# A change to a kernel

A Trainium2 kernel in raw Bass. Each change is traced through the code before it is run; then its result is given, and at the end why.

## The inputs

From the reference program:

~~~python
kernel_name = 'mk_decoder_postln_d1_seqx_r4_be1f2b'
~~~

The reference program's inputs, by name, type and shape:

~~~text
x: float32 [16, 128, 256]
ctx_1024: float32 [16, 128, 256]
L0_attn_Wq: float32 [256, 256]
L0_attn_bq: float32 [256]
L0_attn_Wk: float32 [256, 256]
L0_attn_bk: float32 [256]
L0_attn_Wv: float32 [256, 256]
L0_attn_bv: float32 [256]
L0_attn_Wo: float32 [256, 256]
L0_attn_bo: float32 [256]
L0_attn_ln_g: float32 [256]
L0_attn_ln_b: float32 [256]
L0_xattn_Wq: float32 [256, 256]
L0_xattn_bq: float32 [256]
L0_xattn_Wk: float32 [256, 256]
L0_xattn_bk: float32 [256]
L0_xattn_Wv: float32 [256, 256]
L0_xattn_bv: float32 [256]
L0_xattn_Wo: float32 [256, 256]
L0_xattn_bo: float32 [256]
L0_ffn_wg1: float32 [256, 64]
L0_ffn_bg1: float32 [64]
L0_ffn_wg2: float32 [64, 8]
L0_ffn_w_in: float32 [8, 256, 512]
L0_ffn_w_out: float32 [8, 512, 256]
~~~

## The kernel

This version passes the check below. Parts that the changes do not touch are left out, as marked.

~~~python
from contextlib import ExitStack
import numpy as np
import concourse.bass as bass
from concourse import mybir
f32 = mybir.dt.float32
f16 = mybir.dt.float16
bf16 = mybir.dt.bfloat16
ACT = mybir.ActivationFunctionType
ALU = mybir.AluOpType
AX = mybir.AxisListType
NB, S, D = 16, 128, 256
NH, DH = 16, 16
NE, HID, G = 8, 512, 64
P = 128
KC = D // P
HC = HID // P
# ... lines 17 to 29 stand in the diff
FO, FQ2, FO2, NFL = 0, 256, 512, 768
SO, SK2, SO2 = 768, 1280, 1792
RQV, RO, RV2, RO2, NROW = 0, 512, 768, 1024, 1280
VK, VK2, VQ2, VG, VB, NVEC = 0, 2, 4, 6, 8, 10
def decoder_layer(nc, x, ctx, wpack, rows, vecs, wg1, bg1, wg2, w_in, w_out, out):
    x2d = nc.dram_tensor("x2d", (2 * NB * S + SPARE, D), f32).ap()
    parts = nc.dram_tensor("parts", (2 * NB * S + SPARE, D), f32).ap()
    es = ExitStack()
    with es:
        def sb(name, shape, dt=f32):
            return es.enter_context(nc.sbuf_tensor(name, shape, dt))
        def pair(name, shape, dt=f32):
            return [sb(f"{name}{i}", shape, dt) for i in range(2)]
        def sem(name):
            return es.enter_context(nc.semaphore(name))
        ident = sb("ident", [P, P])
# ... lines 46 to 52 left out
        neghalf = sb("neghalf", [P, NB])
# ... lines 54 to 60 left out
        scratch = sb("scratch", [P, 4096])
# ... lines 62 to 65 left out
        XB = pair("XB", [P, D])
        QV = pair("QV", [P, 2 * D])
        qmax = pair("qmax", [P, NH])
        QS = pair("QS", [P, D])
# ... lines 70 to 77 left out
        QKT = pair("QKT", [P, 2 * KC, P])
        ST = pair("ST", [P, KC, P])
        OT = pair("OT", [P, KC, P])
        bst = [pair(f"bst{n}_", [P, 6]) for n in range(3)]
        mv = [pair(f"mv{n}_", [P, 2]) for n in range(3)]
        veps = [pair(f"veps{n}_", [P, 1]) for n in range(3)]
        rstd = [pair(f"rstd{n}_", [P, 1]) for n in range(3)]
        R = pair("R", [P, 2, D])
# ... lines 86 to 90 left out
        QM = pair("QM", [P, KC, 2, P])
        NM = pair("NM", [P, 4, 32], bf16)
        MT = pair("MT", [P, P], bf16)
        EW = sb("EW", [P, NE, 2, 2048], f16)
        EX = [EW[:, 6 + p, :, :].rearrange("q l n -> q (l n)").bitcast(f32)
# ... lines 96 to 100 left out
        X2 = pair("X2", [P, D])
        X2T = pair("X2T", [P, KC, P])
        rows_all = sb("rows_all", [P, NB, D])
        x_v = x.rearrange("(i p) s d -> i p s d", p=2)
        ctx_v = ctx.rearrange("(i p) s d -> i p s d", p=2)
        rows_v = rows_all[:].rearrange("q (i p) d -> q i p d", p=2)
        spare_v = x2d[2 * NB * S:2 * NB * S + SPARE].rearrange("(i p f s) d -> i p s f d", p=2, f=MAXC // NB, s=S)
        x2d_v = [x2d[k * NB * S:(k + 1) * NB * S].rearrange("(i p s) d -> i p s d", p=2, s=S) for k in range(2)]
        wg1_f = sb("wg1_f", [P, KC, G])
        bg1_c = sb("bg1_c", [G, 1])
        wg2_f = sb("wg2_f", [G, NE])
        GG = scratch[0:G, 0:NB * P]
        GG_v = GG.rearrange("g (i p t) -> g i p t", p=2, t=P)
# ... lines 114 to 118 left out
        PR = sb("PR", [P, NB, NE])
        lower = sb("lower", [P, NE, NE])
        number = sb("number", [P, 2, NB], mybir.dt.int32)
# ... lines 122 to 129 stand in the diff
        ones = sb("ones", [P, P], f16)
        blank = sb("blank", [P, D])
        top = sb("top", [P, 2, NB])
# ... lines 133 to 136 left out
        selh = sb("selh", [P, NB + 1, NE], f16)
        counts = sb("counts", [P, NE])
        over = sb("over", [P, NE, NB])
# ... lines 140 to 142 left out
        end = sb("end", [P, NE])
        SL = sb("SL", [P, NB, NE])
        spick = sb("spick", [P, 2, NB, NE])
        slot_f = sb("slot_f", [P, 2, NB])
# ... lines 147 to 175 stand in the diff
        fve = sb("fve", [P, NB])
        frs = sb("frs", [P, NB])
        bank = [es.enter_context(nc.psum_tensor(f"bank{i}", [P, 512], f32)) for i in range(8)]
        def chunks(t, n, w=P):
            return t[:, 0:n * w].rearrange("p (c w) -> p c w", c=n)
# ... lines 181 to 183 left out
        s_cst, s_cstb = sem("s_cst"), sem("s_cstb")
# ... lines 185 to 198 left out
        s_ve = [sem(f"s_ve{n}") for n in range(3)]
# ... lines 200 to 207 left out
        s_x2st = [sem(f"s_x2st{p}") for p in range(2)]
        s_gg, s_l_ps, s_lsb = sem("s_gg"), sem("s_l_ps"), sem("s_lsb")
        s_gh, s_gcp = sem("s_gh"), sem("s_gcp")
# ... lines 211 to 229 stand in the diff
        def past(row, back):
            return not isinstance(row, int) or row >= back
        def split3(pe, dst, a_h, a_l, b_h, b_l, n=KC):
            for c in range(n):
# ... lines 234 to 241 stand in the diff
            def iteration(half, odd, live):
                for step, lag in steps:
                    if lag in live:
                        at = odd - lag
                        emit(step, 2 * half + at, at % 2, half + at // 2)
            def peeled(i):
                iteration(i // 2, i % 2, [lag for lag in range(last + 1) if 0 <= i - lag < NB])
            for i in range(8):
                peeled(i)
            with eng.Fori(4, NB // 2) as half:
# ... lines 252 to 257 left out
        def _(sp):
            sp.dma_start(vec[:], vecs).then_inc(s_vec_ld, 16)
            sp.dma_start(stage[:, :, 0:512], wpack[:, :, 0:512]).then_inc(s_w_ld[0], 16)
            def load(half, p):
                sp.dma_start(XC[p][:, 0:KC, :].rearrange("p k d -> p (k d)"), x_v[half, p]).then_inc(s_xld[p], 16)
                sp.dma_start(XC[p][:, KC:2 * KC, :].rearrange("p k d -> p (k d)"), ctx_v[half, p]).then_inc(s_cld[p], 16)
            load(0, 0)
            sp.dma_start(stage[:, :, CK:CK + D], wpack[:, :, CK:CK + D]).then_inc(s_w_ld[1], 16)
            sp.dma_start(rowb[:], rows.partition_broadcast(P)).then_inc(s_rows_ld, 16)
            load(0, 1)
            sp.dma_start(wf[:, :, FO:FO + 2 * D], wpack[:, :, SO:SO + 2 * D]).then_inc(s_wo_ld, 16)
            sp.dma_start(stage[:, :, CK2:CK2 + 2 * D], wpack[:, :, SK2:SK2 + 2 * D]).then_inc(s_w_ld[2], 16)
            sp.dma_start(wf[:, :, FO2:FO2 + D], wpack[:, :, SO2:SO2 + D]).then_inc(s_wo2_ld, 16)
            sp.dma_start(bv2[:], rows[RV2:RV2 + D].rearrange("(k p) -> p k", p=P), allow_slow_non_contiguous=True).then_inc(s_bv2_ld, 16)
            sp.dma_start(wg1_f[:], wg1).then_inc(s_g_ld, 16)
            sp.dma_start(bg1_c[:], bg1).then_inc(s_g_ld, 16)
            sp.dma_start(wg2_f[:], wg2).then_inc(s_g_ld, 16)
            sp.wait_ge(s_blank, 2)
            def expert_part(e, p, piece):
                sp.wait_ge(s_ewl, piece - 1)
                sp.dma_start(EWF[p].rearrange("p (k n) -> p k n", k=(KC, HC)[p]), (w_in, w_out)[p][e])\
                  .then_inc(s_ewld[p], 16)
            def emit(step, b, p, half):
                if step == "load" and past(b, 2):
                    sp.wait_ge(s_xcT, b - 1)
                    sp.wait_ge(s_xb, b - 1)
                    load(half, p)
                if step == "weights" and past(b, 4):
                    if past(b, 6):
                        sp.wait_ge(s_ewl, b - 5)
                    else:
                        sp.wait_ge(s_wsp_l, KC * 3)
                    sp.dma_start(EWF[p].rearrange("p (k n) -> p k n", k=(KC, HC)[p]), (w_in, w_out)[p][half - 2])\
                      .then_inc(s_ewld[p], 16)
                if step == "keep":
                    sp.wait_ge(s_x2, b + 1)
                    sp.dma_start(spare_v[half, p], blank[:].unsqueeze(1).to_broadcast([P, MAXC // NB, D])).then_inc(s_spare, 16)
                    sp.dma_start(x2d_v[0][half, p], X2[p][:]).then_inc(s_x2st[p], 16)
                    sp.dma_start(x2d_v[1][half, p], X2[p][:]).then_inc(s_x2st[p], 16)
# ... lines 297 to 317 stand in the diff
                             rows_all[:, GT * g:GT * g + GT, :]).then_inc(s_outs, 16)
            sp.wait_ge(s_outs, 16 * (NB // GT))
        @block.gpsimd
        def _(pool):
            pool.memset(ident[:], 0.0).then_inc(s_cst, 1)
            pool.memset(identb[:], 0.0).then_inc(s_cst, 1)
            pool.memset(blockmask[:], 1.0).then_inc(s_cst, 1)
            pool.memset(pick[:], 0.0).then_inc(s_cst, 1)
            pool.memset(neghalf[:], -0.5).then_inc(s_cst, 1)
            pool.memset(mean[:], 1.0 / D).then_inc(s_cst, 1)
            pool.memset(onesq[:], 0.0).then_inc(s_cst, 1)
            for p in range(2):
                pool.memset(NM[p][:], 0.0).then_inc(s_cst, 1)
                pool.memset(V2[p][:], 0.0).then_inc(s_cst, 1)
            pool.wait_ge(s_cst, 11)
# ... lines 333 to 336 left out
            pool.affine_select(out=bm, in_=bm, compare_op=ALU.is_ge, fill=0.0, base=0,
                               pattern=[[-DH, 8], [0, DH]], channel_multiplier=1).then_inc(s_cstb, 1)
# ... lines 339 to 341 left out
            pool.affine_select(out=bm, in_=bm, compare_op=ALU.is_ge, fill=0.0, base=DH - 1,
                               pattern=[[DH, 8], [0, DH]], channel_multiplier=-1).then_inc(s_cstb, 1)
            for q in range(4):
                pool.affine_select(out=pick[:], in_=pick[:], compare_op=ALU.not_equal, fill=1.0, base=-32 * q,
                                   pattern=[[-1, 4], [0, P]], channel_multiplier=1).then_inc(s_cstb, 1)
                pool.wait_ge(s_cstb, 7 + q)
            pool.memset(lower[:], 1.0).then_inc(s_cst, 1)
            pool.memset(before[:], 1.0).then_inc(s_cst, 1)
            pool.memset(ones[:], 1.0).then_inc(s_cst, 1)
            pool.memset(selh[:], 0.0).then_inc(s_blank, 1)
# ... lines 352 to 358 stand in the diff
                               pattern=[[1, P]], channel_multiplier=-1).then_inc(s_cstb, 1)
            pool.affine_select(out=lower[:], in_=lower[:], compare_op=ALU.is_ge, fill=0.0, base=-1,
                               pattern=[[1, NE], [-1, NE]], channel_multiplier=0).then_inc(s_cstb, 1)
            def power(n, p, b):
                pool.wait_ge(s_ve[n], b + 1)
                pool.tensor_tensor(rstd[n][p][:], veps[n][p][:], neghalf[:, 0:1], ALU.pow).then_inc(s_rs[n], 1)
            def norm(n, p, b, src, dst, signal):
# ... lines 366 to 368 left out
                pool.tensor_scalar(dst, src, mv[n][p][:, 0:1], rstd[n][p][:], ALU.subtract, ALU.mult).then_inc(signal, 1)
            def emit(step, b, p, half):
# ... lines 371 to 405 left out
                if step == "nr":
                    pool.wait_ge(s_cstb, 6)
                    pool.wait_ge(s_nt, b + 1)
                    pool.tensor_scalar(NT[p][:, 1, :, :], NT[p][:, 1, :, :], -1.0, 2.0, ALU.mult, ALU.add).then_inc(s_two, 1)
                    pool.wait_ge(s_two, b + 1)
                    pool.tensor_tensor(O2T[p], O2T[p], NT[p][:, 1, :, :], ALU.mult).then_inc(s_o2T, 1)
                if step == "n2":
                    if past(b, 2):
                        pool.wait_ge(s_x2T, b - 1)
                        pool.wait_ge(s_x2st[p], 16 * b - 16 * p)
# ... lines 416 to 456 stand in the diff
            def weights_high(q):
                cols = (slice(0, 512), slice(512, 768), slice(768, 1280))[q]
                act.wait_ge(s_w_ld[q], 16)
                act.activation(wh[:, :, cols], stage[:, :, cols], ACT.Copy, scale=PSCALE).then_inc(s_wsp_h, 1)
            weights_high(0)
            def gate_hidden(g):
# ... lines 463 to 469 stand in the diff
                if step == "XCTh":
                    act.wait_ge(s_xcT, b + 1)
                    if past(b, 2):
# ... lines 473 to 475 left out
                    copy(XCTh[p][:], chunks(bank[B_XC], 2 * KC), s_xcTh)
                    if isinstance(b, int) and b == 0:
                        weights_high(1)
                        weights_high(2)
                if step == "ke":
# ... lines 481 to 484 left out
                    for c in range(KC):
                        act.activation(KE[p][:, c, :], bank[B_KK][:, c * P:(c + 1) * P], ACT.Exp,
                                       bias=knb[p][:, c:c + 1], scale=1.0 / PSCALE,
# ... lines 488 to 508 left out
                if step == "K2":
# ... lines 510 to 512 left out
                    for c in range(KC):
                        act.activation(K2[p][:, c, :], bank[B_KV][:, c * P:(c + 1) * P], ACT.Identity,
                                       bias=vec[:, VK2 + c:VK2 + c + 1], scale=1.0 / PSCALE).then_inc(s_k2, 1)
# ... lines 516 to 521 left out
                if step == "QM0":
# ... lines 523 to 525 left out
                    for q in range(2):
                        act.activation(QM[p][:, 0, q, :], bank[B_Q2][:, 0:P], ACT.Identity,
                                       bias=bq2m[:, q, 0:1], scale=mask2[:, q:q + 1]).then_inc(s_qm0, 1)
# ... lines 529 to 556 left out
                if step == "gcp":
                    act.wait_ge(s_gh, b + 1)
                    copy(GG_v[:, half, p, :], bank[B_GH][0:G, 0:P], s_gcp)
                if step == "ewh" and past(b, 4):
                    act.wait_ge(s_ewld[p], 8 * b - 16 - 8 * p)
                    act.activation(EW_v[:, half - 2, 0, p, :], EWF[p], ACT.Copy, scale=WSCALE).then_inc(s_ewh, 1)
# ... lines 563 to 566 left out
            act.activation(LE[:], L[:], ACT.Exp).then_inc(s_lsb, 1)
            act.wait_ge(s_pv, 4 * NB)
            for piece in range(12, 2 * NE):
# ... lines 570 to 613 stand in the diff
                act.activation(rows_all[:, b, :], rows_all[:, b, :], ACT.Identity, scale=frs[:, b:b + 1],
                               bias=fnm[:, b:b + 1]).then_inc(s_fy, 1)
        @block.vector
        def _(dve):
            chain = [0]
            def small(op):
                chain[0] += 1
                op.then_inc(s_prep, 1)
                dve.wait_ge(s_prep, chain[0])
# ... lines 623 to 642 left out
            def constants():
                dve.wait_ge(s_cstb, 12)
                small(dve.tensor_copy(number_f[:], number[:]))
                small(dve.tensor_copy(along[:], along_i[:]))
                small(dve.tensor_copy(spare_f[:], spare_i[:]))
                small(dve.tensor_copy(down8[:], down8_i[:]))
            def stats(n, p, b, src):
                if past(b, 2):
                    dve.wait_ge((s_rs[0], s_x1, s_x2)[n], b - 1)
                dve.bn_stats(bst[n][p][:], src).then_inc(s_bs[n], 1)
                dve.wait_ge(s_cstb, 6)
# ... lines 654 to 660 stand in the diff
                    dve.wait_ge(s_xcTh, b + 1)
                    dve.tensor_tensor(XCTl[p][:], chunks(bank[B_XC], 2 * KC), XCTh[p][:], ALU.subtract).then_inc(s_xcTl, 1)
                    if first:
                        weights_low(1)
                if step == "qvsb":
# ... lines 666 to 671 left out
                    dve.scalar_tensor_tensor(QV[p][:], bank[B_QV][:, :], 1.0 / PSCALE, rowb[:, RQV:RQV + 2 * D],
                                             ALU.mult, ALU.add).then_inc(s_qv_sb, 1)
# ... lines 674 to 798 left out
            small(dve.tensor_tensor(over[:], counts[:].unsqueeze(2).to_broadcast([P, NE, NB]),
                                    along[:, 0:NB].unsqueeze(1).to_broadcast([P, NE, NB]), ALU.is_gt))
            small(dve.tensor_reduce(ntile[:], over[:], AX.X, ALU.add))
            small(dve.tensor_tensor(ahead[:], lower[:], ntile[:].unsqueeze(1).to_broadcast([P, NE, NE]), ALU.mult))
            small(dve.tensor_reduce(start[:], ahead[:], AX.X, ALU.add))
            small(dve.scalar_tensor_tensor(SL[:], start[:].unsqueeze(1).to_broadcast([P, NB, NE]), float(TW), place,
                                           ALU.mult, ALU.add))
            for k in range(2):
                small(dve.tensor_tensor(spick[:, k, :, :], sel[:, k, :, :], SL[:], ALU.mult))
                small(dve.tensor_reduce(slot_f[:, k, :], spick[:, k, :, :], AX.X, ALU.add))
            small(dve.tensor_scalar(column[:], slot_f[:], 1.0 / P, -(P - 1) / 2 / P, ALU.mult, ALU.add))
            small(dve.tensor_scalar(column[:], column[:], MAGIC, None, ALU.add))
            small(dve.tensor_scalar(column[:], column[:], MAGIC, None, ALU.subtract))
            dve.scalar_tensor_tensor(place_in[:], column[:], -float(P), slot_f[:], ALU.mult, ALU.add).then_inc(s_slot, 1)
            small(dve.scalar_tensor_tensor(shift[:], number_f[:], -float(2 * NB * S), slot_f[:], ALU.add, ALU.subtract))
            dve.wait_ge(s_slot, 1)
            small(dve.tensor_scalar(top[:], top[:], 1.0 / WSCALE, None, ALU.mult))
            dve.wait_ge(s_ao2, NB)
            dve.wait_ge(s_gg, 4)
            dve.wait_ge(s_l_ps, 4)
            for g in range(4):
                rows = slice(4 * g, 4 * g + 4)
                for k in range(2):
                    dve.tensor_tensor(HOT[k][:, rows, :], along[:].unsqueeze(1).to_broadcast([P, 4, P]),
# ... lines 823 to 841 stand in the diff
            for piece in range(12, 2 * NE):
                e, p = piece // 2, piece % 2
# ... lines 844 to 894 stand in the diff
        @block.tensor
        def _(pe):
            def w(t, col, width):
                return lambda c: t[:, c, col:col + width]
            def feature_major(dst, col, th, tl):
                for f in range(KC):
                    last = split3(pe, dst[:, f * P:(f + 1) * P],
                                  w(wh, col + f * P, P), w(wl, col + f * P, P),
                                  lambda c: th[:, c, :], lambda c: tl[:, c, :])
                return last
# ... lines 905 to 907 left out
            def full(dst, a, b):
                for c in range(KC):
                    last = pe.matmul(dst, a(c), b(c), start=(c == 0), stop=(c == KC - 1))
                return last
            def turn(dst, src, n):
                for c in range(n):
                    last = pe.transpose(dst[:, c * P:(c + 1) * P], src(c), ident[:])
                return last
# ... lines 916 to 921 left out
            def gate_logits(g):
                pe.wait_ge(s_gg, g + 1)
                for b in range(4 * g, 4 * g + 4):
                    last = pe.matmul(bank[B_PV][:, b * NE:(b + 1) * NE], GG[:, b * P:(b + 1) * P], wg2_f[:],
# ... lines 926 to 929 left out
            def emit(step, b, p, half):
# ... lines 931 to 993 left out
                if step == "st":
# ... lines 995 to 999 left out
                    for c in range(KC):
                        last = pe.matmul(bank[B_ST][:, c * P:(c + 1) * P], QKT[p][:, KC + c, :],
# ... lines 1002 to 1050 left out
                if step == "nat":
# ... lines 1052 to 1064 left out
                    for j in range(4):
                        for u in range(4):
                            last = pe.matmul(bank[NAT_BANK[u]][:, j * P:(j + 1) * P], QM[p][rows32(u), j // 2, j % 2, :],
# ... lines 1068 to 1080 left out
                if step == "sc":
# ... lines 1082 to 1098 left out
                    for c in range(KC):
                        for u in range(4):
                            last = pe.matmul(bank[SC_BANK[u]][:, 2 * c * P:2 * (c + 1) * P], K2[p][rows32(u), c, :],
# ... lines 1102 to 1105 left out
                if step == "pv":
# ... lines 1107 to 1117 left out
                    for q in range(2):
                        for u in range(4):
                            last = pe.matmul(bank[B_PV][rows32(u), D:2 * D], onesq[:, q, :], EX[p][:, u, q:4:2, :],
# ... lines 1121 to 1154 left out
            for b in range(NB):
                dst = bank[5][:, (b + 1) * NE:(NB + 1) * NE].rearrange("p (r e) -> p r e", e=NE)
                last = pe.matmul(dst, ones[:], selh[:, b, :].unsqueeze(1).to_broadcast([P, NB - b, NE]),
                                 start=False, stop=(b == NB - 1))
            last.then_inc(s_cnt_ps, 1)
            for b in range(NB):
                for k in range(2):
# ... lines 1162 to 1228 stand in the diff
    a = {k: np.asarray(v) for k, v in inputs.items()}
    def chunked(m):
        return m.reshape(-1, P, m.shape[-1]).transpose(1, 0, 2)
    order = ["attn_Wq", "attn_Wv", "attn_Wk", "attn_Wo", "xattn_Wq", "xattn_Wk", "xattn_Wv", "xattn_Wo"]
    wpack = chunked(np.concatenate([a["L0_" + n].T for n in order], axis=1))
    rows = np.concatenate([a["L0_" + n] for n in ("attn_bq", "attn_bv", "attn_bo", "xattn_bv", "xattn_bo")])
    vecs = np.concatenate([a["L0_" + n].reshape(KC, P).T
                           for n in ("attn_bk", "xattn_bk", "xattn_bq", "attn_ln_g", "attn_ln_b")], axis=1)
# ... lines 1237 to 1256 left out
~~~

## The check

Each version is built for the chip and then run in the instruction-level simulator with its race detector on. The run must end, and the outputs must be finite and agree with the reference within bounds. A version can fail by a data race, a semaphore race, a deadlock, NaN or inf, wrong values, a read of memory that it has not written, or a refusal by the build. The simulator fills memory that was never written with NaN and refuses most reads of bytes that still belong to an earlier tile. The race detector takes semaphore waits and drains, with what follows from them, as order. Queue order serves between TensorE's matmuls and transposes, except in the row-tile case below; on another engine it does not order a compute instruction's write after an earlier compute instruction's read, whatever the distance. It also counts as data races, when nothing orders them, two engines on one PSUM bank and 32-partition quadrant, reads included; two matmuls from different row tiles of one tiling mode into one bank and quadrant; and two Pool instructions in which different Q7 cores both read or both write the same 16 partitions, the cores being counted from each operand's start partition. A wait on an engine's compute instruction covers its earlier compute instructions. Most reads of SBUF or PSUM bytes last written under another tensor's name are refused, padding included.

## Change 1, to the kernel above

~~~diff
--- before.py
+++ after.py
@@ -17,13 +17,11 @@
 WSCALE = 256.0
 PSCALE = 64.0
 EPS = 1e-5
-GT = 4
-HALVES = 2
-TW = HALVES * P
+GT = 2
+TW = P
 MAXT = (2 * NB * S + NE * (TW - 1)) // TW
-TR = 4
-MAXI = -(-MAXT // TR)
-MAXC = MAXI * TR * HALVES
+NX, NY = 8, 4
+MAXC = -(-MAXT // NB) * NB
 SPARE = MAXC * P
 MAGIC = 1.5 * 2 ** 23
 CQV, CK, CK2, CV2, NHL = 0, 512, 768, 1024, 1280
@@ -122,8 +120,8 @@
         number_f = sb("number_f", [P, 2, NB])
         along_i = sb("along_i", [P, P], mybir.dt.int32)
         along = sb("along", [P, P])
-        spare_i = sb("spare_i", [P, MAXC], mybir.dt.int32)
-        spare_f = sb("spare_f", [P, MAXC])
+        spare_i = sb("spare_i", [P, MAXT], mybir.dt.int32)
+        spare_f = sb("spare_f", [P, MAXT])
         down8 = sb("down8", [P, NE])
         down8_i = sb("down8_i", [P, NE], mybir.dt.int32)
         before = sb("before", [P, P], f16)
@@ -147,29 +145,28 @@
         column = sb("column", [P, 2, NB])
         place_in = sb("place_in", [P, 2, NB])
         shift = sb("shift", [P, 2, NB])
-        table = sb("table", [P, MAXC])
-        home = sb("home", [P, MAXC], mybir.dt.int32)
-        gate = sb("gate", [P, MAXC])
-        passed = sb("passed", [P, MAXI * TR, NE])
-        texp_f = sb("texp_f", [P, MAXI * TR])
-        texp = sb("texp", [P, MAXI * TR], mybir.dt.int32)
+        table = sb("table", [P, MAXT])
+        home = sb("home", [P, MAXT], mybir.dt.int32)
+        gate = sb("gate", [P, MAXT])
+        passed = sb("passed", [P, MAXT, NE])
+        texp_f = sb("texp_f", [P, MAXT])
+        texp = sb("texp", [P, MAXT], mybir.dt.int32)
         EW_v = EW[:].rearrange("q e l (p n) -> q e l p n", p=2)
         PT = [EW[:, 2 * k:2 * k + 2, :, :].rearrange("q e l n -> q (e l n)").bitcast(f32)
               .rearrange("q (b d) -> q b d", b=NB) for k in range(2)]
         EWF = [scratch[:, 2048 + 1024 * p:3072 + 1024 * p] for p in range(2)]
-        TX = [sb(f"TX{k}", [P, HALVES, D]) for k in range(TR)]
-        TXh = [t[:].bitcast(f16).rearrange("p (c t) -> p c t", c=KC) for t in (QS[0], QS[1])]
-        TXl = [t[:].bitcast(f16).rearrange("p (c t) -> p c t", c=KC) for t in (XB[0], XB[1])]
-        HF = [scratch[:, 1024 * k:1024 * k + 1024].rearrange("p (h t) -> p h t", h=HC) for k in range(2)]
-        HH = [t[:].bitcast(f16).rearrange("p (h t) -> p h t", h=HC) for t in QV]
-        HL = [t[:].rearrange("p k d -> p (k d)").bitcast(f16).rearrange("p (h t) -> p h t", h=HC) for t in R]
-        Y = [t[:].rearrange("p c t -> p (c t)").rearrange("p (f d) -> p f d", f=HALVES) for t in QKT]
+        TX = [sb(f"TX{k}", [P, D]) for k in range(NX)]
+        TXh = [t[:].bitcast(f16)[:, 0:D].rearrange("p (c t) -> p c t", c=KC) for t in (QS[0], QS[1])]
+        TXl = [t[:].bitcast(f16)[:, 0:D].rearrange("p (c t) -> p c t", c=KC) for t in (XB[0], XB[1])]
+        HF = [scratch[:, 512 * k:512 * k + 512].rearrange("p (h t) -> p h t", h=HC) for k in range(2)]
+        HH = [t[:].bitcast(f16)[:, 0:HID].rearrange("p (h t) -> p h t", h=HC) for t in QV]
+        HL = [t[:].rearrange("p k d -> p (k d)").bitcast(f16)[:, 0:HID].rearrange("p (h t) -> p h t", h=HC) for t in R]
+        Y = [QKT[k // 2][:].rearrange("p c t -> p (c t)")[:, k % 2 * D:k % 2 * D + D] for k in range(NY)]
         HOT = [weights[:, 2048 * k:2048 * k + 2048].rearrange("p (b t) -> p b t", b=NB) for k in range(2)]
-        COLS = rows_all[:].rearrange("p b d -> p (b d)")[:, 0:2 * NB * 2 * MAXC]\
+        COLS = rows_all[:].rearrange("p b d -> p (b d)")[:, 0:2 * NB * 2 * MAXT]\
             .rearrange("p (k b v c) -> p k b v c", k=2, b=NB, v=2)
-        HOTC = scratch[:, 0:2 * NB * MAXC].rearrange("p (k b c) -> p k b c", k=2, b=NB)
-        gate_v = gate[:].rearrange("q (i k f) -> q i k f", k=TR, f=HALVES)
-        texp_v = texp[0:1, :].rearrange("q (i k) -> q i k", k=TR)
+        HOTC = scratch[:, 0:2 * NB * MAXT].rearrange("p (k b c) -> p k b c", k=2, b=NB)
+        texp_v = texp[0:1, :]
         fst = sb("fst", [P, NB, 6])
         fmv = sb("fmv", [P, NB, 2])
         fnm = sb("fnm", [P, NB])
@@ -211,19 +208,18 @@
         s_ewld = [sem(f"s_ewld{q}") for q in range(2)]
         s_cnt_sel = sem("s_cnt_sel")
         s_spare, s_cnt_ps, s_slot = sem("s_spare"), sem("s_cnt_ps"), sem("s_slot")
-        s_x2ld = sem("s_x2ld")
         s_hot, s_cols, s_tab_ps, s_table = sem("s_hot"), sem("s_cols"), sem("s_tab_ps"), sem("s_table")
-        s_tld = [[sem(f"s_tld{k}{f}") for f in range(HALVES)] for k in range(TR)]
+        s_tld = [sem(f"s_tld{k}") for k in range(NX)]
         s_tT, s_tTh, s_tTl = sem("s_tT"), sem("s_tTh"), sem("s_tTl")
         s_y, s_texp = sem("s_y"), sem("s_texp")
         s_yld = [sem(f"s_yld{g}") for g in range(NB // GT)]
         s_blank = sem("s_blank")
         s_ewh, s_ewl, s_up, s_hf = sem("s_ewh"), sem("s_ewl"), sem("s_up"), sem("s_hf")
         s_hh, s_hl, s_dn = sem("s_hh"), sem("s_hl"), sem("s_dn")
-        s_put = [[sem(f"s_put{k}{f}") for f in range(HALVES)] for k in range(2)]
+        s_put = [sem(f"s_put{k}") for k in range(NY)]
         s_fst, s_fve, s_frs = sem("s_fst"), sem("s_fve"), sem("s_frs")
         s_fy, s_outs = sem("s_fy"), sem("s_outs")
-        s_fs0, s_fnm = sem("s_fs0"), sem("s_fnm")
+        s_fnm = sem("s_fnm")
         B_XC, B_QV, B_KK, B_QK, B_ST, B_O, B_S0, B_AO, B_X1, B_KV = 4, 0, 7, 0, 1, 3, 4, 6, 3, 2
         B_Q2, B_Q2B, B_MT, B_PV, B_AO2, B_X2, B_GH, B_BO2 = 5, 0, 5, 7, 1, 0, 6, 5
         NAT_BANK, SC_BANK = (0, 7, 6, 5), (2, 1, 4, 3)
@@ -234,8 +230,6 @@
                 for i, (a, b) in enumerate(((a_h, b_h), (a_h, b_l), (a_l, b_h))):
                     last = pe.matmul(dst, a(c), b(c), start=(c == 0 and i == 0), stop=(c == n - 1 and i == 2))
             return last
-        def within(t):
-            return not isinstance(t, int) or t < MAXT
         def pipeline(eng, order, emit):
             steps = [(word[:-2], int(word[-1])) for word in order.split()]
             last = max(lag for _, lag in steps)
@@ -297,21 +291,12 @@
             pipeline(sp, "load/0 weights/0 keep/7", emit)
             for piece in range(12, 2 * NE):
                 expert_part(piece // 2, piece % 2, piece)
-            sp.wait_ge(s_tab_ps, 1)
-            sp.wait_ge(s_x2st[0], 16 * NB)
-            sp.wait_ge(s_x2st[1], 16 * NB)
+            for r in range(NY):
+                sp.wait_ge(s_put[r], 16 * len(range(r, MAXT, NY)))
             for g in range(NB // GT):
-                sp.dma_start(rows_all[:, GT * g:GT * g + GT, :],
-                             x2d[0:NB * S].rearrange("(b s) d -> s b d", s=S)[:, GT * g:GT * g + GT, :])\
-                  .then_inc(s_x2ld, 16)
-            for f in range(HALVES):
-                sp.wait_ge(s_put[0][f], 16 * ((MAXT + 1) // 2))
-                sp.wait_ge(s_put[1][f], 16 * (MAXT // 2))
-            for g in range(NB // GT):
-                for k in range(2):
-                    sp.dma_start(PT[k][:, GT * g:GT * g + GT, :],
-                                 parts[k * NB * S:(k + 1) * NB * S].rearrange("(b s) d -> s b d", s=S)
-                                 [:, GT * g:GT * g + GT, :]).then_inc(s_yld[g], 16)
+                sp.dma_start(PT[0][:, GT * g:GT * g + GT, :],
+                             parts[0:NB * S].rearrange("(b s) d -> s b d", s=S)[:, GT * g:GT * g + GT, :])\
+                  .then_inc(s_yld[g], 16)
             for g in range(NB // GT):
                 sp.wait_ge(s_fy, GT * (g + 1))
                 sp.dma_start(out.rearrange("b p d -> p b d")[:, GT * g:GT * g + GT, :],
@@ -352,7 +337,7 @@
             pool.memset(blank[:], 0.0).then_inc(s_blank, 1)
             pool.iota(number[:].rearrange("q k b -> q (k b)"), [[P, 2 * NB]], base=0, channel_multiplier=1).then_inc(s_cst, 1)
             pool.iota(along_i[:], [[1, P]], base=0, channel_multiplier=0).then_inc(s_cst, 1)
-            pool.iota(spare_i[:], [[P, MAXC]], base=2 * NB * S, channel_multiplier=1).then_inc(s_cst, 1)
+            pool.iota(spare_i[:], [[P, MAXT]], base=2 * NB * S, channel_multiplier=1).then_inc(s_cst, 1)
             pool.iota(down8_i[:], [[-1, NE]], base=NE, channel_multiplier=0).then_inc(s_cst, 1)
             pool.wait_ge(s_cst, 18)
             pool.affine_select(out=before[:], in_=before[:], compare_op=ALU.is_ge, fill=0.0, base=-1,
@@ -416,41 +401,30 @@
                     norm(2, p, b, R2[p], X2[p][:], s_x2)
             pipeline(pool, "pw0/2 qn/1 n1/2 xb/0 x1b/2 n2/5 nr/4 qs/0", emit)
             def gather(t):
-                if t >= TR:
-                    pool.wait_ge(s_tT, t - TR + 1)
-                for f in range(HALVES):
-                    pool.nop(nofuse=True)
-                    pool.indirect_dma_start(TX[t % TR][:, f, :], None, x2d,
-                                            bass.IndirectOffsetOnAxis(ap=home[:, HALVES * t + f:HALVES * t + f + 1], axis=0))\
-                        .then_inc(s_tld[t % TR][f], 16)
+                if t >= NX:
+                    pool.wait_ge(s_y, t - NX + 1)
+                pool.nop(nofuse=True)
+                pool.indirect_dma_start(TX[t % NX][:], None, x2d, bass.IndirectOffsetOnAxis(ap=home[:, t:t + 1], axis=0))\
+                    .then_inc(s_tld[t % NX], 16)
             def put(t):
-                pool.wait_ge(s_y, 2 * t + 2)
-                for f in range(HALVES):
-                    pool.nop(nofuse=True)
-                    pool.indirect_dma_start(parts, bass.IndirectOffsetOnAxis(ap=home[:, HALVES * t + f:HALVES * t + f + 1], axis=0),
-                                            Y[t % 2][:, f, :], None).then_inc(s_put[t % 2][f], 16)
+                pool.wait_ge(s_y, t + 1)
+                pool.nop(nofuse=True)
+                pool.indirect_dma_start(parts, bass.IndirectOffsetOnAxis(ap=home[:, t:t + 1], axis=0), Y[t % NY], None)\
+                    .then_inc(s_put[t % NY], 16)
             pool.wait_ge(s_spare, 16 * NB)
             for p in range(2):
                 pool.wait_ge(s_x2st[p], 16 * NB)
             pool.wait_ge(s_table, 2)
-            for t in range(TR):
+            for t in range(NX):
                 gather(t)
             for t in range(MAXT):
-                if t + TR < MAXT:
-                    gather(t + TR)
                 put(t)
+                if t + NX < MAXT:
+                    gather(t + NX)
             for g in range(NB // GT):
-                rows4 = slice(GT * g, GT * g + GT)
-                pool.wait_ge(s_x2ld, 16 * (NB // GT))
-                pool.wait_ge(s_yld[g], 32)
-                pool.tensor_tensor(rows_all[:, rows4, :], rows_all[:, rows4, :], PT[0][:, rows4, :], ALU.add)\
-                    .then_inc(s_fs0, 1)
-                if g >= 1:
-                    pool.wait_ge(s_fve, g)
-                    pool.tensor_tensor(frs[:, GT * g - GT:GT * g], fve[:, GT * g - GT:GT * g],
-                                       neghalf[:, 0:GT], ALU.pow).then_inc(s_frs, 1)
-            pool.wait_ge(s_fve, NB // GT)
-            pool.tensor_tensor(frs[:, NB - GT:NB], fve[:, NB - GT:NB], neghalf[:, 0:GT], ALU.pow).then_inc(s_frs, 1)
+                rows = slice(GT * g, GT * g + GT)
+                pool.wait_ge(s_fve, g + 1)
+                pool.tensor_tensor(frs[:, rows], fve[:, rows], neghalf[:, 0:GT], ALU.pow).then_inc(s_frs, 1)
         @block.scalar
         def _(act):
             act.preload_act_table_set("natural_log_exp_and_others")
@@ -463,7 +437,7 @@
                 act.wait_ge(s_gcp, 4 * g + 4)
                 act.wait_ge(s_g_ld, 48)
                 act.activation(GG[:, 512 * g:512 * g + 512], GG[:, 512 * g:512 * g + 512], ACT.Gelu,
-                               bias=bg1_c[:]).then_inc(s_gg, 1)
+                               bias=bg1_c[:], scale=2.0).then_inc(s_gg, 1)
             def copy(dst, src, signal, scale=1.0):
                 act.activation(dst, src, ACT.Copy, scale=scale).then_inc(signal, 1)
             def emit(step, b, p, half):
@@ -570,44 +544,33 @@
                 e, p = piece // 2, piece % 2
                 act.wait_ge(s_ewld[p], 16 * e + 16)
                 act.activation(EW_v[:, e, 0, p, :], EWF[p], ACT.Copy, scale=WSCALE).then_inc(s_ewh, 1)
-            def tile_high(t, k):
+            def tile_high(t):
                 act.wait_ge(s_tT, t + 1)
-                if past(t, 2):
+                if t >= 2:
                     act.wait_ge(s_up, t - 1)
-                copy(TXh[k % 2][:], bank[6 + k % 2][:, :].rearrange("p (c t) -> p c t", c=KC), s_tTh)
-            def hidden(t, k):
+                copy(TXh[t % 2], chunks(bank[6 + t % 2], KC), s_tTh)
+            def hidden(t):
                 act.wait_ge(s_up, t + 1)
-                if past(t, 2):
-                    act.wait_ge(s_hl, 2 * (t - 1))
-                for g in range(2):
-                    act.activation(HF[k % 2][:, 2 * g:2 * g + 2, :],
-                                   bank[2 * (k % 2) + g][:, :].rearrange("p (h t) -> p h t", h=2),
-                                   ACT.Gelu, scale=1.0 / WSCALE).then_inc(s_hf, 1)
-            def gated(i, k):
-                t = TR * i + k
-                act.wait_ge(s_dn, t + 1)
-                if past(t, 2):
-                    act.wait_ge(s_put[k % 2][0], 16 * (TR // 2 * i + k // 2))
-                if past(t, 2):
-                    act.wait_ge(s_put[k % 2][1], 16 * (TR // 2 * i + k // 2))
-                for f in range(HALVES):
-                    act.activation(Y[k % 2][:, f, :], bank[4 + k % 2][:, f * D:(f + 1) * D], ACT.Copy,
-                                   scale=gate_v[:, i, k, f:f + 1]).then_inc(s_y, 1)
+                if t >= 2:
+                    act.wait_ge(s_hl, t - 1)
+                    act.wait_ge(s_dn, t - 1)
+                for dst, signal in ((HF, s_hf), (HH, s_hh)):
+                    act.activation(dst[t % 2], chunks(bank[t % 2], HC), ACT.Gelu, scale=2.0 / WSCALE).then_inc(signal, 1)
             act.wait_ge(s_table, 2)
-            tile_high(0, 0)
-            tile_high(1, 1)
-            hidden(0, 0)
-            def tiles(i, n=TR):
-                for k in range(n):
-                    if within(TR * i + k + 2):
-                        tile_high(TR * i + k + 2, k + 2)
-                    if within(TR * i + k + 1):
-                        hidden(TR * i + k + 1, k + 1)
-                    gated(i, k)
-            tiles(0)
-            with act.Fori(1, MAXI - 1) as i:
-                tiles(i)
-            tiles(MAXI - 1, MAXT - TR * (MAXI - 1))
+            tile_high(0)
+            tile_high(1)
+            hidden(0)
+            for t in range(MAXT):
+                if t + 2 < MAXT:
+                    tile_high(t + 2)
+                if t + 1 < MAXT:
+                    hidden(t + 1)
+            for r in range(NY):
+                act.wait_ge(s_put[r], 16 * len(range(r, MAXT, NY)))
+            for g in range(NB // GT):
+                act.dma_start(PT[1][:, GT * g:GT * g + GT, :],
+                              parts[NB * S:2 * NB * S].rearrange("(b s) d -> s b d", s=S)[:, GT * g:GT * g + GT, :])\
+                   .then_inc(s_yld[g], 16)
             for b in range(NB):
                 if b % GT == 0:
                     act.wait_ge(s_fnm, b // GT + 1)
@@ -654,7 +617,8 @@
                 dve.wait_ge(s_bs[n], b + 1)
                 dve.bn_aggr(mv[n][p][:], bst[n][p][:]).then_inc(s_mv[n], 1)
                 dve.wait_ge(s_mv[n], b + 1)
-                dve.tensor_scalar(veps[n][p][:], mv[n][p][:, 1:2], EPS, None, ALU.add).then_inc(s_ve[n], 1)
+                grow = (1.0, 1.0, 4.0)[n]
+                dve.tensor_scalar(veps[n][p][:], mv[n][p][:, 1:2], grow, grow * EPS, ALU.mult, ALU.add).then_inc(s_ve[n], 1)
             def emit(step, b, p, half):
                 first = isinstance(b, int) and b == 0
                 if step == "XCTl":
@@ -823,19 +787,19 @@
                                       place_in[:, k, rows].unsqueeze(2).to_broadcast([P, 4, P]), ALU.is_equal)\
                        .then_inc(s_hot, 1)
                     small(dve.tensor_tensor(HOTC[:, k, rows, :],
-                                            along[:, 0:MAXC].unsqueeze(1).to_broadcast([P, 4, MAXC]),
-                                            column[:, k, rows].unsqueeze(2).to_broadcast([P, 4, MAXC]), ALU.is_equal))
+                                            along[:, 0:MAXT].unsqueeze(1).to_broadcast([P, 4, MAXT]),
+                                            column[:, k, rows].unsqueeze(2).to_broadcast([P, 4, MAXT]), ALU.is_equal))
                     for v, value in enumerate((shift, top)):
                         dve.tensor_tensor(COLS[:, k, rows, v, :], HOTC[:, k, rows, :],
-                                          value[:, k, rows].unsqueeze(2).to_broadcast([P, 4, MAXC]), ALU.mult)\
+                                          value[:, k, rows].unsqueeze(2).to_broadcast([P, 4, MAXT]), ALU.mult)\
                            .then_inc(s_cols, 1)
             dve.wait_ge(s_tab_ps, 1)
-            small(dve.tensor_tensor(table[:], bank[6][:, 0:MAXC], spare_f[:], ALU.add))
+            small(dve.tensor_tensor(table[:], bank[6][:, 0:MAXT], spare_f[:], ALU.add))
             dve.tensor_copy(home[:], table[:]).then_inc(s_table, 1)
-            dve.tensor_copy(gate[:], bank[6][:, MAXC:2 * MAXC]).then_inc(s_table, 1)
+            dve.tensor_copy(gate[:], bank[6][:, MAXT:2 * MAXT]).then_inc(s_table, 1)
             small(dve.tensor_tensor(end[:], start[:], ntile[:], ALU.add))
-            small(dve.tensor_tensor(passed[:], end[:].unsqueeze(1).to_broadcast([P, MAXI * TR, NE]),
-                                    along[:, 0:MAXI * TR].unsqueeze(2).to_broadcast([P, MAXI * TR, NE]), ALU.is_le))
+            small(dve.tensor_tensor(passed[:], end[:].unsqueeze(1).to_broadcast([P, MAXT, NE]),
+                                    along[:, 0:MAXT].unsqueeze(2).to_broadcast([P, MAXT, NE]), ALU.is_le))
             small(dve.tensor_reduce(texp_f[:], passed[:], AX.X, ALU.add))
             small(dve.tensor_scalar(texp_f[:], texp_f[:], float(NE - 1), None, ALU.min))
             dve.tensor_copy(texp[:], texp_f[:]).then_inc(s_texp, 1)
@@ -844,51 +808,48 @@
                 dve.wait_ge(s_ewh, piece + 1)
                 dve.scalar_tensor_tensor(EW_v[:, e, 1, p, :], EWF[p], WSCALE, EW_v[:, e, 0, p, :],
                                          ALU.mult, ALU.subtract).then_inc(s_ewl, 1)
-            def tile_low(t, k):
+            def tile_low(t):
                 dve.wait_ge(s_tTh, t + 1)
-                if past(t, 2):
+                if t >= 2:
                     dve.wait_ge(s_up, t - 1)
-                dve.tensor_tensor(TXl[k % 2][:], bank[6 + k % 2][:, :].rearrange("p (c t) -> p c t", c=KC),
-                                  TXh[k % 2][:], ALU.subtract).then_inc(s_tTl, 1)
-            def split_hidden(t, k):
-                for g in range(2):
-                    part = slice(2 * g, 2 * g + 2)
-                    dve.wait_ge(s_hf, 2 * t + g + 1)
-                    if past(t, 2):
-                        dve.wait_ge(s_dn, t - 1)
-                    dve.tensor_copy(HH[k % 2][:, part, :], HF[k % 2][:, part, :]).then_inc(s_hh, 1)
-                    dve.wait_ge(s_hh, 2 * t + g + 1)
-                    dve.tensor_tensor(HL[k % 2][:, part, :], HF[k % 2][:, part, :], HH[k % 2][:, part, :], ALU.subtract)\
-                       .then_inc(s_hl, 1)
-            tile_low(0, 0)
-            tile_low(1, 1)
-            split_hidden(0, 0)
-            def tiles(i, n=TR):
-                for k in range(n):
-                    if within(TR * i + k + 2):
-                        tile_low(TR * i + k + 2, k + 2)
-                    if within(TR * i + k + 1):
-                        split_hidden(TR * i + k + 1, k + 1)
-            tiles(0)
-            with dve.Fori(1, MAXI - 1) as i:
-                tiles(i)
-            tiles(MAXI - 1, MAXT - TR * (MAXI - 1))
+                dve.tensor_tensor(TXl[t % 2], chunks(bank[6 + t % 2], KC), TXh[t % 2], ALU.subtract).then_inc(s_tTl, 1)
+            def hidden_low(t):
+                dve.wait_ge(s_hf, t + 1)
+                dve.wait_ge(s_hh, t + 1)
+                if t >= 2:
+                    dve.wait_ge(s_dn, t - 1)
+                dve.tensor_tensor(HL[t % 2], HF[t % 2], HH[t % 2], ALU.subtract).then_inc(s_hl, 1)
+            def gated(t):
+                dve.wait_ge(s_dn, t + 1)
+                if t >= NY:
+                    dve.wait_ge(s_put[t % NY], 16 * (t // NY))
+                dve.scalar_tensor_tensor(Y[t % NY], bank[4 + t % 2][:, 0:D], gate[:, t:t + 1], TX[t % NX][:],
+                                         ALU.mult, ALU.add).then_inc(s_y, 1)
+            tile_low(0)
+            tile_low(1)
+            hidden_low(0)
+            for t in range(MAXT):
+                if t + 2 < MAXT:
+                    tile_low(t + 2)
+                if t + 1 < MAXT:
+                    hidden_low(t + 1)
+                gated(t)
             def shift_rows(g):
-                rows4 = slice(GT * g, GT * g + GT)
+                rows = slice(GT * g, GT * g + GT)
                 dve.wait_ge(s_frs, g + 1)
-                dve.scalar_tensor_tensor(fnm[:, rows4], fmv[:, rows4, 0], -1.0, frs[:, rows4], ALU.mult, ALU.mult)\
+                dve.scalar_tensor_tensor(fnm[:, rows], fmv[:, rows, 0], -1.0, frs[:, rows], ALU.mult, ALU.mult)\
                    .then_inc(s_fnm, 1)
             for g in range(NB // GT):
-                rows4 = slice(GT * g, GT * g + GT)
-                dve.wait_ge(s_fs0, g + 1)
-                small(dve.tensor_tensor(rows_all[:, rows4, :], rows_all[:, rows4, :], PT[1][:, rows4, :], ALU.add))
+                rows = slice(GT * g, GT * g + GT)
+                dve.wait_ge(s_yld[g], 32)
+                small(dve.tensor_tensor(rows_all[:, rows, :], PT[0][:, rows, :], PT[1][:, rows, :], ALU.add))
                 for b in range(GT * g, GT * g + GT):
                     dve.bn_stats(fst[:, b, :], rows_all[:, b, :]).then_inc(s_fst, 1)
                 for b in range(GT * g, GT * g + GT):
                     dve.wait_ge(s_fst, 2 * GT * g + b % GT + 1)
                     dve.bn_aggr(fmv[:, b, :], fst[:, b, :]).then_inc(s_fst, 1)
                 dve.wait_ge(s_fst, 2 * GT * (g + 1))
-                dve.tensor_scalar(fve[:, rows4], fmv[:, rows4, 1], EPS, None, ALU.add).then_inc(s_fve, 1)
+                dve.tensor_scalar(fve[:, rows], fmv[:, rows, 1], EPS, None, ALU.add).then_inc(s_fve, 1)
                 if g >= 1:
                     shift_rows(g - 1)
             shift_rows(NB // GT - 1)
@@ -1162,67 +1123,55 @@
                     n = 2 * b + k
                     pe.wait_ge(s_hot, 2 * (b // 4) + k + 1)
                     pe.wait_ge(s_cols, 4 * (b // 4) + 2 * k + 2)
-                    last = pe.matmul(bank[6][:, 0:2 * MAXC], HOT[k][:, b, :],
+                    last = pe.matmul(bank[6][:, 0:2 * MAXT], HOT[k][:, b, :],
                                      COLS[:, k, b, :, :].rearrange("p v c -> p (v c)"),
                                      start=(n == 0), stop=(n == 2 * NB - 1))
             last.then_inc(s_tab_ps, 1)
-            def tile_turn(i, k):
-                t = TR * i + k
-                for f in range(HALVES):
-                    pe.wait_ge(s_tld[k][f], 16 * i + 16)
-                if past(t, 2):
+            def tile_turn(t):
+                pe.wait_ge(s_tld[t % NX], 16 * (t // NX) + 16)
+                if t >= 2:
                     pe.wait_ge(s_tTl, t - 1)
-                for f in range(HALVES):
-                    for c in range(KC):
-                        last = pe.transpose(bank[6 + k % 2][:, c * TW + f * P:c * TW + (f + 1) * P],
-                                            TX[k][:, f, c * P:(c + 1) * P], ident[:])
-                last.then_inc(s_tT, 1)
-            def expert_of(i, k):
-                return pe.value_load(texp_v[:, i + k // TR, k % TR:k % TR + 1], min_val=0, max_val=NE - 1)
-            def up(t, k, e):
+                turn(bank[6 + t % 2], lambda c: TX[t % NX][:, c * P:(c + 1) * P], KC).then_inc(s_tT, 1)
+            def expert_of(t):
+                return pe.value_load(texp_v[:, t:t + 1], min_val=0, max_val=NE - 1)
+            def up(t, e):
                 pe.wait_ge(s_tTl, t + 1)
-                if past(t, 2):
-                    pe.wait_ge(s_hf, 2 * (t - 1))
+                if t >= 2:
+                    pe.wait_ge(s_hf, t - 1)
+                    pe.wait_ge(s_hh, t - 1)
                 wi_h, wi_l = (EW_v[:, e, lo, 0, :].rearrange("p (k h) -> p k h", k=KC) for lo in range(2))
                 for h in range(HC):
-                    last = split3(pe, bank[2 * (k % 2) + h // 2][:, h % 2 * TW:(h % 2 + 1) * TW],
+                    last = split3(pe, bank[t % 2][:, h * P:(h + 1) * P],
                                   lambda c: wi_h[:, c, h * P:(h + 1) * P], lambda c: wi_l[:, c, h * P:(h + 1) * P],
-                                  lambda c: TXh[k % 2][:, c, :], lambda c: TXl[k % 2][:, c, :])
+                                  lambda c: TXh[t % 2][:, c, :], lambda c: TXl[t % 2][:, c, :])
                 last.then_inc(s_up, 1)
-            def down(t, k, e, following=None):
+            def down(t, e):
                 loaded = None
-                pe.wait_ge(s_hl, 2 * t + 2)
-                if past(t, 2):
-                    pe.wait_ge(s_y, 2 * (t - 1))
+                pe.wait_ge(s_hl, t + 1)
+                if t >= 2:
+                    pe.wait_ge(s_y, t - 1)
                 wo_h, wo_l = (EW_v[:, e, lo, 1, :].rearrange("p (k d) -> p k d", k=HC) for lo in range(2))
                 for h in range(HC):
                     for i, (a, b) in enumerate(((HH, wo_h), (HH, wo_l), (HL, wo_h))):
-                        for f in range(HALVES):
-                            last = pe.matmul(bank[4 + k % 2][:, f * D:(f + 1) * D], a[k % 2][:, h, f * P:(f + 1) * P],
-                                             b[:, h, :], start=(h == 0 and i == 0 and f == 0),
-                                             stop=(h == HC - 1 and i == 2 and f == HALVES - 1))
-                    if h == 0 and following is not None:
-                        loaded = expert_of(*following)
+                        last = pe.matmul(bank[4 + t % 2][:, 0:D], a[t % 2][:, h, :], b[:, h, :],
+                                         start=(h == 0 and i == 0), stop=(h == HC - 1 and i == 2))
+                    if h == 0 and t + 2 < MAXT:
+                        loaded = expert_of(t + 2)
                 last.then_inc(s_dn, 1)
                 return loaded
             pe.wait_ge(s_texp, 1)
             pe.wait_ge(s_ewl, 2 * NE)
             pe.wait_ge(s_table, 2)
-            tile_turn(0, 0)
-            tile_turn(0, 1)
-            up(0, 0, expert_of(0, 0))
-            def tiles(i, n=TR):
-                e, e_next = expert_of(i, 0), expert_of(i, 1)
-                for k in range(n):
-                    if within(TR * i + k + 2):
-                        tile_turn(i + (k + 2) // TR, (k + 2) % TR)
-                    if within(TR * i + k + 1):
-                        up(TR * i + k + 1, k + 1, e_next)
-                    e, e_next = e_next, down(TR * i + k, k, e, (i, k + 2) if k + 1 < n else None)
-            tiles(0)
-            with pe.Fori(1, MAXI - 1) as i:
-                tiles(i)
-            tiles(MAXI - 1, MAXT - TR * (MAXI - 1))
+            tile_turn(0)
+            tile_turn(1)
+            e, e_next = expert_of(0), expert_of(1)
+            up(0, e)
+            for t in range(MAXT):
+                if t + 2 < MAXT:
+                    tile_turn(t + 2)
+                if t + 1 < MAXT:
+                    up(t + 1, e_next)
+                e, e_next = e_next, down(t, e)
 def kernel(**inputs):
     import concourse.bacc as bacc
     from concourse.bass_utils import run_bass_kernel_spmd
~~~

### Trace

1. The diff in order.
- Constants: GT=2, TW=128. MAXT=(4096+8·127)//128=5112//128=39. NX=8, NY=4, MAXC=48, SPARE=6144.
- Tables `spare_*`, `table`, `home`, `gate`, `passed`, `texp` become MAXT wide.
- TX becomes 8×[P,256]. TXh/TXl/HH/HL use half of their hosts, HF uses scratch 0:1024, and Y is four slices of QKT.
- Semaphores: `s_tld`×8, `s_put`×4, `s_yld`×8; `s_x2ld` and `s_fs0` are gone.
- SP: waits on puts, then loads PT[0]. Pool: gather/put per 128 rows, and only `frs` in the tail.
- ACT: gate Gelu scale 2, `hidden` writes HF and HH, and ACT loads PT[1]. DVE: `veps` grows by 4 for n=2, `hidden_low`, `gated` with residual, tail sum.
- PE: unrolled loop, banks 0/1 up, 4/5 down, 6/7 turn.

2. Arithmetic. For n=2, veps=4·var+4·EPS, so `pow` -0.5 gives half the rstd and X2 = x/2. The gate layer uses `scale=2.0` with the bias added after the scale (`func(scale*in+bias)`), so it matches. `hidden` uses `2.0 / WSCALE`: up=(x/2)·256W, giving Wx. `gated`: bank(256·h·Wo)·gate(top/256)+x/2. The two parts sum to x plus both experts. The final norm sees the same row as before.

3. Slots. Each token picks an expert at most once, so an expert has ≤2048 rows = 16 tiles. `over` has thresholds 0..15, which count 16 exactly. The line that scales `counts` before `over` is left out. `SL` uses float(TW), and column/place_in are the floor and remainder by 128. The tile total is ≤39 = MAXT. home = number for filled slots, otherwise 4096+slot ≤ 9087, inside 10240. Spare rows: f=48//16=3, 16·3·128=6144, all zeroed, and Pool waits `s_spare` 256. Empty slots give 0·gate+0.

4. Shapes. COLS takes 2·16·2·39=2496 of 4096, and HOTC 1248, below EWF's 2048. The matmul is 78 columns wide. TXh: QS as f16 has 512, and 0:256 is used. HH: 512 of 1024. HL is the same. Y[3]=QKT[1] columns 256:512. PT[k]: 2·2·2048 f16 = 4096 f32 = 16·256. TX holds 8·1024 B = 8192 B, as 4·2048 B did, so its space does not grow.

5. Is TX overwritten early? Gather(8) waits `s_y` ≥1, which is gated(0), the DVE reader of TX[0]. gated(0) waited `s_dn` 1, and PE issues turn(0) before down(0). The Trainium skill states under TensorE that matmuls complete in program order, so the PE reader is covered too. Gather(38) follows put(30) and waits `s_y` 31: gated(30), slot 6. Correct. `s_tld[6]` for t=38: 16·4+16=80, five gathers (6,14,22,30,38). One is in flight per semaphore.

6. Y and `s_put`. gated(4) waits `s_put[0]`≥16: put(0). gated(38) waits `s_put[2]`≥144: nine earlier puts (2..34). Put(t) waits `s_y` t+1. Final waits are 160,160,160,144 for r=0..3, matching 10,10,10,9. Concurrent puts write distinct rows, since each slot has its own home.

7. Banks 0/1. up(2) waits `s_hf` 1 and `s_hh` 1, hence both ACT reads of hidden(0). Each signal rises once per tile. up(38) waits 37 of each = hidden(36). Both reads are on ACT, so no second engine reads that bank.

8. HF/HH/HL. hidden(2) waits `s_hl` 1 (DVE has read HF[0], HH[0]) and `s_dn` 1 (PE has read HH[0]). hidden_low(2) waits `s_hf` 3, `s_hh` 3 and `s_dn` 1 for HL[0]. First writes: hidden(0) follows `s_up` 1, behind PE's waits on `s_texp`, `s_ewl` 16 and `s_table` 2. HOTC's DVE readers precede those. The attention readers of QV and R are left out, but their results feed the routing table.

9. Banks 6/7 and TXh/TXl. turn(2) waits `s_tTl` 1; tile_low(0) waited `s_tTh` 1, so both the ACT and DVE reads are over. tile_high(2) waits `s_tT` 3 and `s_up` 1; through turn(2) the DVE read of TXh[0] is ordered too. tile_low(2) waits `s_up` 1 before TXl[0]. turn(0) into bank 6 follows `s_table` 2, which covers the gate copy out of the table.

10. Banks 4/5. down(2) waits `s_y` 1, gated(0). gated has one PSUM input, one SBUF input and an SBUF pointer scalar, all from partition 0, so the limit of one PSUM tensor input holds. Its `gate` was written by DVE itself: the chain `s_table` → PE → `s_dn` orders it.

11. Can the engines lock? PE: turn0, turn1, up0, then turn2 (needs low0), up1 (low1), down0 (hl0). ACT: high0, high1, hidden0, high2 (`s_tT` 3, `s_up` 1), hidden1 (`s_up` 2). DVE: low0, low1, hlow0, low2, hlow1, gated0. Middle trip t=20: up21 needs hidden19, which needed down17. down20 needs hl20 and gated18, all from earlier trips. Pool put(20) needs gated20, and gather28 is well ahead of turn22. At the end, down(37) loads nothing, and expert 38 was loaded in down(36). up(38) and down(38) use it. No cycle.

12. Tail. SP and ACT both wait on all puts before writing EW bytes. Put(38) follows gated(38) and down(38), so PE has finished reading EW. `s_yld[g]` gets 16 from SP and 16 from ACT, and DVE waits 32, the full total. Both PT halves are then complete. rows_all is written by DVE: COLS was read by PE before `s_tab_ps`, which DVE waited on. No x2d load is left to need the removed `s_x2ld`.

13. Statistics. With GT=2, g=1: stats bring `s_fst` from 4 to 6, the waits are 5 and 6, aggregates reach 8, wait 8. `s_fve` 8 times, and Pool waits g+1. `s_frs` 8, and shift_rows(7) waits 8. ACT row b waits `s_fnm` b//2+1, which follows frs, fnm and the stats reads. Outputs: 8 DMAs, wait 128.

14. Removed names (`within`, TR, HALVES, MAXI) have no printed use left. Net semaphores rise by two; the total cannot be formed from the print.

15. Weighing. The riskiest new access is the late DVE read of TX in `gated`, closed by gather's `pool.wait_ge(s_y, t - NX + 1)`. Next is the doubled ACT read of banks 0/1, closed by the two waits in `up`. No fault was found. What remains is the left-out scaling of `counts` and register pressure in the unrolled PE loop. The forecast is that the version passes.

Verdict before the run: it passes the check (chance of passing: 86 in 100).

### Result

The version passed the check. It also gave the right result on a Trainium2 chip.

## Why change 1 passed

A near version failed with a data race:

~~~text
RaceCondition: Single-core race (core 0)
WRITE(parts) without proper synchronization with prior op WRITE(parts) that updates s_put2 to 16, but this WRITE only waited on s_put2 >= 0. Both are SDMA packets (numbered per (queue, engine) ring, over the whole run, in the order their producers registered them): prior is packet #12 on SWDGE queue 0 (qPoolDynamic) engine 8; current is packet #14 on SWDGE queue 0 (qPoolDynamic) engine 8: same ring (engine 8), but no packet from #12 up to (not including) #14 carries DMB or WB, and a bit on the later packet itself orders nothing before it. Remedy: DMB or WB on the earlier packet (or one between [cut]
[cut]
~~~

From that version to this one (the hunks that bear on the fault; 4 others are left out):

~~~diff
--- before.py
+++ after.py
@@ -22,5 +22,6 @@
 MAXT = (2 * NB * S + NE * (TW - 1)) // TW
 NX, NY = 8, 4
-SPARE = P
+MAXC = -(-MAXT // NB) * NB
+SPARE = MAXC * P
 MAGIC = 1.5 * 2 ** 23
 CQV, CK, CK2, CV2, NHL = 0, 512, 768, 1024, 1280
@@ -337,5 +338,5 @@
             pool.iota(number[:].rearrange("q k b -> q (k b)"), [[P, 2 * NB]], base=0, channel_multiplier=1).then_inc(s_cst, 1)
             pool.iota(along_i[:], [[1, P]], base=0, channel_multiplier=0).then_inc(s_cst, 1)
-            pool.iota(spare_i[:], [[0, MAXT]], base=2 * NB * S, channel_multiplier=1).then_inc(s_cst, 1)
+            pool.iota(spare_i[:], [[P, MAXT]], base=2 * NB * S, channel_multiplier=1).then_inc(s_cst, 1)
             pool.iota(down8_i[:], [[-1, NE]], base=NE, channel_multiplier=0).then_inc(s_cst, 1)
             pool.wait_ge(s_cst, 18)
@@ -774,6 +775,6 @@
             small(dve.tensor_scalar(column[:], column[:], MAGIC, None, ALU.subtract))
             dve.scalar_tensor_tensor(place_in[:], column[:], -float(P), slot_f[:], ALU.mult, ALU.add).then_inc(s_slot, 1)
+            small(dve.scalar_tensor_tensor(shift[:], number_f[:], -float(2 * NB * S), slot_f[:], ALU.add, ALU.subtract))
             dve.wait_ge(s_slot, 1)
-            small(dve.scalar_tensor_tensor(shift[:], number_f[:], -float(2 * NB * S), place_in[:], ALU.add, ALU.subtract))
             small(dve.tensor_scalar(top[:], top[:], 1.0 / WSCALE, None, ALU.mult))
             dve.wait_ge(s_ao2, NB)
~~~

The easy break is in `parts`. `put(t)` waits only for `s_y`, and `gated` waits for the put four tiles earlier, so puts of neighbouring tiles are in flight together. They are safe only if they write different rows.

The closing line is `pool.iota(spare_i[:], [[P, MAXT]], base=2 * NB * S, channel_multiplier=1)`. An empty slot keeps 4096+128c+p, at most 9087 of 10240 rows. A filled slot gets its own `number`, because `shift` subtracts the whole `slot_f`.

The near version used `[[0, MAXT]]`, `SPARE = P` and `place_in`. Every tile with empty slots then wrote its padding to the same rows 4096 to 4223. The message names two writes of `parts`, the earlier one updating `s_put2` and the later one having waited only for `s_put2 >= 0`. An update of `s_put2` to 16 is the first put on that semaphore, `put(2)`. The later one is a put of a following tile before tile 6, since `gated(6)` waits for `s_put[2]` at 16. Which tile it is is not printed.

The deciding rule, from the Trainium skill's DMA page and the message alike, is that the same queue or engine does not order two DMA writes of the same rows; a completion wait does. The `spare_v` writes zero the enlarged gather area, and the `16 * NB` wait orders them before the gathers.

The trace in hindsight. The forecast was right. Step 6 decided it: concurrent puts write distinct rows "since each slot has its own home", resting on step 3's 4096+slot. Step 15 ranked the TX read as riskiest and did not name the padding rows.

One false step: 11, "gather28 is well ahead of turn22". `gather(28)` waits `s_y` 21, hence `gated(20)` and `down(20)`, which PE issues after `tile_turn(22)`. Tile 22 needs `gather(22)`, issued after `put(14)`, so there is still no cycle.

Steps 3 (scaling of `counts`), 8 (attention readers) and 14 (semaphore total) leaned on left-out lines. The pass settles them for this build and these inputs, together with the register doubt of step 15.

To carry over. When indirect scatters of several tiles may be in flight together, check that padding slots too get rows of their own in every tile, or that a completion wait separates the scatters; queue order does not.
